# A change to a kernel

A Trainium2 kernel in raw Bass. Each change is traced through the code before it is run; then its result is given, and at the end why.

## The inputs

From the reference program:

~~~python
kernel_name = 'mk_conv_preact_d4_conv_nchw32_ce6e27'
~~~

The reference program's inputs, by name, type and shape:

~~~text
x: float32 [16, 32, 256, 256]
L0_conv_coeff_real: float32 [32, 32, 32, 32]
L0_conv_coeff_imag: float32 [32, 32, 32, 32]
L0_conv_proj: float32 [32, 32]
L1_conv_weights: float32 [4, 256, 256]
L1_conv_conv_w: float32 [32, 128]
L1_conv_conv_b: float32 [32]
L2_conv_w1: float32 [32, 128]
L2_conv_b1: float32 [128]
L2_conv_w2: float32 [128, 288]
L2_conv_b2: float32 [288]
L3_conv_mlp_w: float32 [1, 1]
L3_conv_mlp_b: float32 [1]
L3_conv_conv_w: float32 [32, 64, 1, 1]
L3_conv_conv_b: float32 [32]
L3_conv_convout_w: float32 [32, 2, 7, 7]
L3_conv_convout_b: float32 [32]
~~~

## The kernel

This version passes the check below. Parts that the changes do not touch are left out, as marked.

~~~python
from contextlib import ExitStack
import numpy as np
import concourse.bass as bass
from concourse import mybir
F32 = mybir.dt.float32
ALU = mybir.AluOpType
ACT = mybir.ActivationFunctionType
AX = mybir.AxisListType
P = 128
C = 32
H = W = 256
Q = P // C
# ... lines 13 to 22 left out
    def __init__(self, eng, sem, base=0):
        self.eng, self.sem, self.base, self.n = eng, sem, base, 0
# ... lines 25 to 28 left out
def phase_sem(nc, mem, name):
    handle = nc.alloc_semaphore(name=name)
    mem.sems.append(handle)
    return handle
def wait_alone(eng, sem, value, passed):
    eng.wait_ge(sem, value)
    eng.sem_inc(passed, 1)
# ... lines 36 to 44 left out
def loads(eng, sem, pairs):
    for dst, src in pairs:
        eng.dma_start(dst, src).then_inc(sem, 16)
# ... lines 48 to 57 left out
def setup_phase(nc, top, io, gates, x2_guard, t):
    with Phase(nc) as mem:
        sb = lambda n, s: mem.enter_context(nc.sbuf_tensor(n, s, F32))
# ... lines 61 to 66 left out
        with nc.Block() as block:
            @block.sync
            def _(sp):
                sp.dma_start(raw[:, :, :, :], io["scan_w"].rearrange("d (p l) k -> p d l k", p=P)).then_inc(s["raw"], 16)
                n = 6
                for dst, src, m in ((wd, "conv1_T", 4), (wm, "conv3_T", 2)):
                    for i in range(m):
                        sp.dma_start(dst[:, i, :], bass.AP(io[src].tensor, i * C * C, [[C, C], [0, Q], [1, C]])).then_inc(s["small"], 16)
                for name, src in (("bias1", "conv1_b"), ("bias3", "conv3_b"), ("bias_att", "att_b")):
                    sp.dma_start(t[name][:, :], bass.AP(io[src].tensor, 0, [[1, C], [0, Q], [1, 1]])).then_inc(s["small"], 16)
# ... lines 77 to 91 left out
            def _(dve):
# ... lines 93 to 95 left out
                for k, (dst, src, m) in enumerate(((t["w_dir"], wd, 4), (t["w_mix"], wm, 2))):
                    for i in range(m):
                        dve.tensor_tensor(dst[:, i, :].rearrange("p (o q) -> p o q", q=Q),
                                          src[:, i, :].unsqueeze(2).to_broadcast([P, C, Q]),
                                          t["quarter"][:, :].unsqueeze(1).to_broadcast([P, C, Q]), ALU.mult).then_inc(s["wide"], 1)
# ... lines 101 to 104 left out
            def _(act):
                act.wait_ge(s["raw"], 16)
                act.wait_ge(s["zeroed"], 2)
                for i in range(4):
                    fwd = i % 2 == 0
                    dst = sig[:, i, :, 1:H] if fwd else sig[:, i, :, 0:H - 1]
                    src = raw[:, i, :, 0:H - 1] if fwd else raw[:, i, :, 1:H]
                    last = act.activation(dst, src, ACT.Sigmoid)
                last.then_inc(s["sig"], 1)
def stats_from_rows(nc, top, tag, NB, bn, mask, norm):
    E = NB * C * 2
    with Phase(nc) as mem:
        sb = lambda n, s: mem.enter_context(nc.sbuf_tensor(tag + n, s, F32))
# ... lines 118 to 121 left out
        ps = mem.enter_context(nc.psum_tensor(tag + "ps", [P, E], F32))
# ... lines 123 to 125 left out
        with nc.Block() as block:
            @block.vector
            def _(dve):
# ... lines 129 to 132 left out
                ch.then(dve.tensor_reduce(mg[:, :], ps[:, :].rearrange("p (g e) -> p g e", e=4), AX.X, ALU.add))
                ch.then(dve.tensor_tensor(dev[:, :].rearrange("p (g e) -> p g e", e=4),
                                          mean_i.rearrange("p (g e) -> p g e", e=4),
                                          mg[:, :].unsqueeze(2).to_broadcast([P, NB * G, 4]), ALU.subtract))
# ... lines 137 to 140 left out
                ch.then(dve.tensor_reduce(vg[:, :], ps[:, :].rearrange("p (g e) -> p g e", e=4), AX.X, ALU.add))
                rstd_of(nc, dve, ch, s["root"], s["rooted"], vg[:, :], rg[:, :], tg[:, :])
                for k, v in enumerate((rg, mg)):
                    ch.then(dve.tensor_tensor(spread[:, k, :, :], v[:, :].rearrange("p (b g) -> p b g", g=G),
                                              mask.unsqueeze(1).to_broadcast([P, NB, G]), ALU.mult))
# ... lines 146 to 149 left out
            def _(pe):
                for k in range(2):
                    pe.wait_ge(s["feed"], k + 1)
                    src = mean_i if k == 0 else dev[:, :]
                    for n in range(0, E, 512):
                        m = min(512, E - n)
                        last = nc.tensor.matmul(ps[:, n:n + m], ones[:, :], src[:, n:n + m], start=True, stop=True)
# ... lines 157 to 161 left out
def stats_from_quarters(nc, top, tag, NB, mv, avg_in, avg_out, norm):
    with Phase(nc) as mem:
        sb = lambda n, s: mem.enter_context(nc.sbuf_tensor(tag + n, s, F32))
        dev = sb("dev", [P, NB])
        var, rs, tmp = sb("var", [P, NB]), sb("rs", [P, NB]), sb("tmp", [P, NB])
        ps = mem.enter_context(nc.psum_tensor(tag + "ps", [P, 3, 512], F32))
        s = {n: phase_sem(nc, mem, (tag + n)) for n in ("dve", "mm", "feed", "root", "rooted")}
        with nc.Block() as block:
            @block.vector
            def _(dve):
                ch = Chain(dve, s["dve"])
                dve.wait_ge(s["mm"], 1)
                ch.then(dve.tensor_copy(norm[:, :, 2], ps[:, 0, 0:NB]))
                ch.then(dve.tensor_tensor(dev[:, :], mv[:, :, 0], ps[:, 2, 0:NB], ALU.subtract))
# ... lines 176 to 179 left out
                ch.then(dve.tensor_copy(var[:, :], ps[:, 1, 0:NB]))
# ... lines 181 to 184 left out
            def _(pe):
                nc.tensor.matmul(ps[:, 2, 0:NB], avg_in[:, :], mv[:, :, 0], start=True, stop=True)
                nc.tensor.matmul(ps[:, 0, 0:NB], avg_out[:, :], mv[:, :, 0], start=True, stop=True).then_inc(s["mm"], 1)
                pe.wait_ge(s["feed"], 1)
                nc.tensor.matmul(ps[:, 1, 0:NB], avg_out[:, :], dev[:, :], start=True, stop=True).then_inc(s["mm"], 1)
# ... lines 190 to 195 left out
def spectrum_phase(nc, top, NB, x, io, bn, X):
    with Phase(nc) as mem:
        sb = lambda n, s: mem.enter_context(nc.sbuf_tensor("sp_" + n, s, F32))
# ... lines 199 to 207 left out
        sem = lambda n: phase_sem(nc, mem, ("sp_" + n))
# ... lines 209 to 212 left out
        def pipeline(eng, tile, turn, modes):
            def image(b, first):
                for k in range(NCG):
                    tile(b, k)
                    if k == 1 and not first:
                        modes(b - 1)
                    if k >= 1:
                        turn(b, k - 1)
                    elif not first:
                        turn(b - 1, NCG - 1)
            image(0, True)
            with eng.Fori(1, NB) as b:
                image(b, False)
            turn(NB - 1, NCG - 1)
            modes(NB - 1)
        with nc.Block() as block:
            @block.sync
            def _(sp):
                loads(sp, small, [(fh[:, :, :], io["dft_h"].rearrange("(t p) k -> p t k", p=P)),
                                  (fw[:, :, :, :], io["dft_w"].rearrange("(t p) a k -> p t a k", p=P)), (ident[:, :], io["ident"])])
                with sp.Fori(0, NB) as b:
# ... lines 234 to 241 left out
            def _(pe):
# ... lines 243 to 246 left out
                def tile(b, k):
                    pe.wait_ge(x_full[k], 32 * b + 32)
                    pe.wait_ge(b_copied, b * NCG + k + 1)
                    for m in range(2):
                        for h in range(2):
                            for t in range(2):
                                last = nc.tensor.matmul(psA[64 * t:64 * t + 64, k % 2, m, :].rearrange("p (e w) -> p e w", e=2), fh[:, h, :],
                                                        xin[:, k, h, 4 * m + t:4 * m + t + 3:2, :],
                                                        start=(h == 0), stop=(h == 1), tile_position=(0, 64 * t))
# ... lines 256 to 300 left out
            def _(dve):
                dve.sem_inc(x_free_dve, 4)
                with dve.Fori(0, NB) as b:
# ... lines 304 to 308 left out
def mixing_phase(nc, top, NB, io, X, norm, Y, maps):
# ... lines 310 to 312 left out
    with Phase(nc) as mem:
        sb = lambda n, s: mem.enter_context(nc.sbuf_tensor("mx_" + n, s, F32))
# ... lines 315 to 324 left out
        sem = lambda n: phase_sem(nc, mem, ("mx_" + n))
# ... lines 326 to 329 left out
        with nc.Block() as block:
            @block.sync
            def _(sp):
# ... lines 333 to 338 left out
                with sp.Fori(0, NG // 2) as pair:
# ... lines 340 to 346 left out
            def _(pool):
                pool.memset(zero[:, :], 0.0).then_inc(border, 1)
                pool.wait_ge(border, 1)
                with pool.Fori(0, NB) as b:
# ... lines 351 to 353 left out
            def _(dve):
# ... lines 355 to 360 left out
                with dve.Fori(0, NG // 2) as pair:
                    for u in range(2):
# ... lines 363 to 368 left out
                        dve.tensor_tensor(Xg[:, :, :], X[:, :, bass.ds(g * 64, 64)],
                                          norm[:, :, 0].unsqueeze(2).to_broadcast([P, NB, 64]), ALU.mult).then_inc(spread, 1)
# ... lines 371 to 376 left out
            def _(pe):
# ... lines 378 to 387 left out
                def modes(pair, u):
# ... lines 389 to 391 left out
                    for e in range(4):
                        pe.wait_ge(y_copied, g * 4 + e + 1)
                        for i in range(8):
                            k2 = 8 * e + i
                            W = W3[:, u, k2 // NQ, k2 % NQ, :, :].rearrange("p a o -> p (a o)")
# ... lines 397 to 401 left out
                with pe.Fori(0, NG // 2 - 1) as pair:
# ... lines 403 to 410 left out
            def _(act):
# ... lines 412 to 415 left out
                with act.Fori(0, NG // 2) as pair:
# ... lines 417 to 429 left out
def inverse_phase(nc, top, NB, x, io, Y, x1, bn):
    with Phase(nc) as mem:
        sb = lambda n, s: mem.enter_context(nc.sbuf_tensor("iv_" + n, s, F32))
# ... lines 433 to 439 left out
        sem = lambda n: phase_sem(nc, mem, ("iv_" + n))
        passed = sem("passed")
# ... lines 442 to 446 left out
        with nc.Block() as block:
            @block.sync
            def _(sp):
                loads(sp, small, [(eh[:, :], io["idft_h"]), (fw[:, :, :], io["idft_w"].rearrange("p (a w) -> p a w", a=2))])
                def load_modes(b, u):
                    for a in range(2):
                        for v in range(2):
                            row = (a ^ v) * 32
                            sp.dma_start(Yb[row:row + 32, u, :, v, :], Y[b, a].rearrange("o k l -> k o l")).then_inc(y_full[u], 16)
# ... lines 456 to 465 left out
                if NB > 2:
                    with sp.Fori(1, NB // 2) as pair:
# ... lines 468 to 472 left out
            def _(pool):
                with pool.Fori(0, NB // 2) as pair:
                    for u in range(2):
                        for k in range(NCG):
                            slot = u * NCG + k
                            wait_alone(pool, x_done, (pair * 2 + u) * NCG + k + 1, passed)
# ... lines 479 to 483 left out
            def _(pe):
# ... lines 485 to 495 left out
                def image(b, u, final):
                    pe.wait_ge(z_copied, b * 8 + 10)
                    for op in range(C // 2):
                        pe.wait_ge(added, b * 16 + op + 1)
                        for h in range(2):
                            last = nc.tensor.matmul(psI[:, (2 * op) % 4 + h, :, :].rearrange("p o w -> p (o w)"), Z[:, u, op, h * P:(h + 1) * P],
                                                    fw[:, :, :].rearrange("p o w -> p (o w)"), start=True, stop=True)
                        last.then_inc(i_ready, 1)
                        if op % 2 == 1 and not final:
                            rows(b + 1, 1 - u, op // 2)
                for n in range(8):
                    rows(0, 0, n)
                if NB > 2:
                    with pe.Fori(0, NB // 2 - 1) as pair:
                        for u in range(2):
                            image(pair * 2 + u, u, False)
                for u in range(2):
                    image(NB - 2 + u, u, u == 1)
            @block.scalar
            def _(act):
                act.sem_inc(z_copied, 2)
                with act.Fori(0, NB // 2) as pair:
# ... lines 518 to 524 left out
            def _(dve):
# ... lines 526 to 529 left out
                def image(pair, u):
                    b = pair * 2 + u
                    for k in range(NCG):
                        slot = u * NCG + k
                        dve.wait_ge(x_full[slot], pair * 32 + 32)
                        for i in range(CG // 2):
                            op = k * (CG // 2) + i
                            dve.wait_ge(i_ready, b * 16 + op + 18)
                            bank = (2 * op) % 4
                            xs = xin[:, slot, 2 * i:2 * i + 2, :, :]
                            dve.tensor_tensor(xs, xs, psI[:, bank:bank + 2, :, :].rearrange("p h c w -> p c h w"), ALU.add).then_inc(added, 1)
                        dve.wait_ge(added, b * 16 + (k + 1) * (CG // 2) + 2)
                        for c in range(CG):
                            last = dve.bn_stats(bn[:, b, k * CG + c, :], xin[:, slot, c, :, :])
                        last.then_inc(x_done, 1)
                negate(0, 0)
                if NB > 2:
                    with dve.Fori(0, NB // 2 - 1) as pair:
                        negate(pair, 1)
                        image(pair, 0)
                        negate(pair + 1, 0)
                        image(pair, 1)
                negate(NB // 2 - 1, 1)
                for u in range(2):
                    image(NB // 2 - 1, u)
# ... lines 555 to 568 left out
        last = dve.tensor_tensor_scan(flat(M[:, d, :], r), flat(gate[d], r), flat(S[:, d, :], r), 0.0, ALU.mult, ALU.min)
# ... lines 570 to 574 left out
def mix_directions(nc, ps, S, M, w_pos, w_neg, first, extra=None):
    for k in range(LE // 512):
        e = slice(k * 512, (k + 1) * 512)
        out = ps[:, k, :]
# ... lines 579 to 588 left out
def vertical_phase(nc, top, NB, x1, gates, t, norm, pb):
    with Phase(nc) as mem:
        sb = lambda n, s: mem.enter_context(nc.sbuf_tensor("ve_" + n, s, F32))
        img = sb("img", [P, 2, H, QR])
        xn, gt = sb("xn", [P, 2, LE]), sb("gate", [P, 4, 2, LE])
        S, M = sb("S", [P, 2, 2, LE]), sb("M", [P, 2, 2, LE])
        coef = sb("coef", [P, 2, 3])
        ps = mem.enter_context(nc.psum_tensor("ve_ps", [P, 4, 2, 512], F32))
        sem = lambda n: phase_sem(nc, mem, ("ve_" + n))
        img_full, img_out = [sem(f"img_full{i}") for i in range(2)], [sem(f"img_out{i}") for i in range(2)]
        gate_full = [sem(f"gate_full{i}") for i in range(4)]
        coef_ready, xn_ready, step, mixed, evac = sem("coef_ready"), sem("xn_ready"), sem("step"), sem("mixed"), sem("evac")
# ... lines 601 to 606 left out
        with nc.Block() as block:
            @block.sync
            def _(sp):
# ... lines 610 to 614 left out
                def image(b, u, first, last):
                    for k in range(NCH):
                        sp.wait_ge(step, (b * NCH + k) * 8 + 16)
                        load_gates((k + 3) % 4, (k + 3) % NCH)
                        if not first and k in STORE_AT:
                            sp.wait_ge(evac, b * NCH + 4)
                            move(sp, b - 1, STORE_AT.index(k), 1 - u, True, img_out[1 - u])
                        if not last and k in LOAD_AT:
                            if not first:
                                sp.wait_ge(img_out[1 - u], (b + u) * 32)
                            move(sp, b + 1, LOAD_AT.index(k), 1 - u, False, img_full[1 - u])
# ... lines 626 to 629 left out
                image(0, 0, True, False)
                image(1, 1, False, False)
                if NB > 4:
                    with sp.Fori(1, NB // 2 - 1) as pair:
                        for u in range(2):
                            image(pair * 2 + u, u, False, False)
                image(NB - 2, 0, False, False)
                image(NB - 1, 1, False, True)
                sp.wait_ge(evac, NB * NCH + 4)
# ... lines 639 to 645 left out
            def _(act):
                act.sem_inc(evac, 4)
                def unload(b, u, j):
                    act.wait_ge(mixed, b * NCH + j + 3)
                    act.activation(img[:, u, :, j * LN:(j + 1) * LN].rearrange("p h l -> p l h"),
                                   ps[:, j % 4, :, :].rearrange("p k (l r) -> p (k l) r", r=H), ACT.Copy).then_inc(evac, 1)
                def image(b, u, first):
                    if not first:
                        act.wait_ge(mixed, b * NCH)
                    act.activation(coef[:, u, :], norm[:, b, :], ACT.Copy).then_inc(coef_ready, 1)
                    act.wait_ge(coef_ready, b + 1)
                    act.wait_ge(img_full[u], b * 32 + (64 - 32 * u))
                    for k in range(NCH):
                        act.wait_ge(step, (b * NCH + k) * 8 + 8)
                        act.activation(xn[:, k % 2, :].rearrange("p (l r) -> p l r", r=H),
                                       img[:, u, :, k * LN:(k + 1) * LN].rearrange("p h l -> p l h"),
                                       ACT.Identity, scale=coef[:, u, 0:1], bias=coef[:, u, 1:2]).then_inc(xn_ready, 1)
                        if k >= 2:
                            unload(b, u, k - 2)
                        elif not first:
                            unload(b - 1, 1 - u, NCH - 2 + k)
                image(0, 0, True)
                image(1, 1, False)
                with act.Fori(1, NB // 2) as pair:
                    for u in range(2):
                        image(pair * 2 + u, u, False)
# ... lines 672 to 674 left out
            def _(dve):
                dve.sem_inc(step, 16)
                with dve.Fori(0, NB // 2) as pair:
# ... lines 678 to 685 left out
            def _(pe):
                pe.sem_inc(mixed, 2)
                with pe.Fori(0, NB) as b:
                    for k in range(NCH):
                        n = b * NCH + k
                        pe.wait_ge(step, n * 8 + 24)
                        pe.wait_ge(evac, n + 1)
                        mix_directions(nc, ps[:, k % 4, :, :], S[:, k % 2, :, :], M[:, k % 2, :, :],
                                       t["w_dir"], t["w_neg"], 2).then_inc(mixed, 1)
def horizontal_phase(nc, top, NB, x1, pb, gates, t, norm, x2, mv):
    with Phase(nc) as mem:
        sb = lambda n, s: mem.enter_context(nc.sbuf_tensor("ho_" + n, s, F32))
# ... lines 698 to 700 left out
        S, M = sb("S", [P, 2, 2, LE]), sb("M", [P, 2, 2, LE])
# ... lines 702 to 704 left out
        ps = mem.enter_context(nc.psum_tensor("ho_ps", [P, 4, 2, 512], F32))
        sem = lambda n: phase_sem(nc, mem, ("ho_" + n))
        passed = sem("passed")
# ... lines 708 to 711 left out
        xn_ready, step, mixed, evac, added, stat, agg_done = (sem("xn_ready"), sem("step"), sem("mixed"), sem("evac"), sem("added"), sem("stat"), sem("agg"))
        part = lambda a, b, k: a[b].rearrange("c (q r) w -> (c q) (r w)", q=Q)[:, k * LE:(k + 1) * LE]
        with nc.Block() as block:
            @block.sync
            def _(sp):
# ... lines 717 to 721 left out
                def image(b, first):
                    for k in range(NCH):
                        if first and k % (NCH // GP) == 0:
                            load_gates(k // (NCH // GP))
                        sp.wait_ge(stat, b * NCH + k + 1)
                        sp.dma_start(x_in[:, k % 4, :], part(x1, b, k)).then_inc(x_full[k % 4], 16)
                        sp.wait_ge(mixed, b * NCH + k + 1)
                        sp.dma_start(pb_in[:, k % 2, :, :], pb[b].rearrange("c s q r l -> (c s) q (r l)")[:, :, k * LN * QR:(k + 1) * LN * QR]).then_inc(pb_full[k % 2], 16)
                image(0, True)
                with sp.Fori(1, NB) as b:
                    image(b, False)
            @block.scalar
            def _(act):
                act.sem_inc(evac, 4)
# ... lines 736 to 741 left out
                def rectify(b, k):
# ... lines 743 to 746 left out
                    act.activation(y[:, k % 2, :], ps[:, k % 4, :, :].rearrange("p k n -> p (k n)"), ACT.Relu,
                                   bias=t["bias1"][:, 0:1]).then_inc(evac, 1)
                def image(b, first):
                    act.wait_ge(xn_ready, b * NCH + 1)
                    act.activation(coef[:, :], norm[:, b, :], ACT.Copy).then_inc(coef_ready, 1)
                    act.wait_ge(coef_ready, b + 1)
                    for k in range(NCH):
                        n = b * NCH + k
                        act.wait_ge(x_full[k % 4], b * (4 * NCH) + 16 * (k // 4 + 1))
                        act.wait_ge(step, n * 8 + 8)
                        act.activation(xn[:, k % 2, :], x_in[:, k % 4, :], ACT.Identity,
                                       scale=coef[:, 0:1], bias=coef[:, 1:2]).then_inc(xn_ready, 1)
                        if k >= 3:
                            store(b, k - 3)
                        elif not first:
                            store(b - 1, NCH - 3 + k)
                        if k >= 2:
                            rectify(b, k - 2)
                        elif not first:
                            rectify(b - 1, NCH - 2 + k)
                image(0, True)
                with act.Fori(1, NB) as b:
                    image(b, False)
# ... lines 770 to 776 left out
            def _(dve):
# ... lines 778 to 780 left out
                def add(b, k):
                    m = b * NCH + k
                    dve.wait_ge(evac, m + 5)
# ... lines 784 to 790 left out
                def aggregate(b):
                    wait_alone(dve, stat, b * NCH + NCH + 4, passed)
# ... lines 793 to 795 left out
                def image(b, first):
                    for k in range(NCH):
                        n = b * NCH + k
                        if first and k % (NCH // GP) == 0:
                            dve.wait_ge(gate_full[k // (NCH // GP)], 32)
                        dve.wait_ge(xn_ready, n + 2)
                        dve.wait_ge(mixed, n + 1)
                        scan_chunk(dve, n, xn[:, k % 2, :], [gt[:, d, k * LE:(k + 1) * LE] for d in range(2)],
                                   S[:, k % 2, :, :], M[:, k % 2, :, :], step)
                        if k >= 2:
                            add(b, k - 2)
                        elif not first:
                            add(b - 1, NCH - 2 + k)
                            if k == 1:
                                aggregate(b - 1)
                image(0, True)
                with dve.Fori(1, NB) as b:
                    image(b, False)
                for k in (NCH - 2, NCH - 1):
                    add(NB - 1, k)
                aggregate(NB - 1)
            @block.tensor
            def _(pe):
                pe.sem_inc(mixed, 2)
                with pe.Fori(0, NB) as b:
                    for k in range(NCH):
                        n = b * NCH + k
                        pe.wait_ge(step, n * 8 + 24)
                        pe.wait_ge(pb_full[k % 2], b * (8 * NCH) + 16 * (k // 2 + 1))
                        pe.wait_ge(evac, n + 1)
                        mix_directions(nc, ps[:, k % 4, :, :], S[:, k % 2, :, :], M[:, k % 2, :, :],
                                       t["w_dir"], t["w_neg"], 0, (t["ident"][:, :], pb_in[:, k % 2, :, :].rearrange("p q (r l) -> p r q l", l=QR))).then_inc(mixed, 1)
RT = 4
RE = RT * W
TAPS = 9
def kernels_phase(nc, top, NB, mv, norm, io, kern, shift, mean, avg):
    with Phase(nc) as mem:
        sb = lambda n, s: mem.enter_context(nc.sbuf_tensor("kn_" + n, s, F32))
        w1, b1 = sb("w1", [P, P]), sb("b1", [P, 1])
        w2, b2, ones = sb("w2", [P, C * TAPS]), sb("b2", [1, C * TAPS]), sb("ones", [1, NB])
        w2q, b2q = sb("w2q", [P, TAPS, Q, C]), sb("b2q", [1, TAPS, Q, C])
        turn = sb("turn", [P, P])
        pooled, hid = sb("pooled", [P, NB]), sb("hid", [P, NB])
        rs, total = sb("rs", [P, NB]), sb("total", [P, NB])
        ps = mem.enter_context(nc.psum_tensor("kn_ps", [P, 4, 512], F32))
        s = {n: phase_sem(nc, mem, ("kn_" + n)) for n in ("small", "dve", "pooled", "mm", "hid", "wide")}
        with nc.Block() as block:
            @block.sync
            def _(sp):
                loads(sp, s["small"], [
                    (w1[:, :], bass.AP(io["mlp_w1"].tensor, 0, [[P, C], [0, Q], [1, P]])),
                    (b1[:, :], io["mlp_b1"]), (w2[:, :], io["mlp_w2"]), (b2[:, :], io["mlp_b2"]),
                    (turn[:, :], io["cq_to_qc"]), (avg[0][:, :], io["avg_jc"]), (avg[1][:, :], io["avg_jc_cq"])])
            @block.vector
            def _(dve):
                ch = Chain(dve, s["dve"])
                dve.wait_ge(s["small"], 112)
                dve.memset(ones[:, :], 1.0).then_inc(s["wide"], 1)
                for q in range(Q):
                    for src, dst in ((w2, w2q), (b2, b2q)):
                        dve.tensor_copy(dst[:, :, q, :], src[:, :].rearrange("p (c t) -> p t c", t=TAPS)).then_inc(s["wide"], 1)
                ch.then(dve.tensor_tensor(pooled[:, :], mv[:, :, 0], norm[:, :, 2], ALU.subtract))
                ch.then(dve.scalar_tensor_tensor(pooled[:, :], pooled[:, :], 1.0 / Q, norm[:, :, 0], ALU.mult, ALU.mult))
                dve.sem_inc(s["pooled"], 1)
                dve.wait_ge(s["mm"], 2)
                ch.then(dve.tensor_copy(mean[:, :], ps[:, 1, 0:NB]))
                ch.then(dve.tensor_copy(rs[:, :], ps[:, 2, 0:NB]))
                dve.wait_ge(s["mm"], 3)
                ch.then(dve.tensor_tensor(kern[:, :, :], ps[:, 3, 0:TAPS * NB].rearrange("p (t b) -> p b t", t=TAPS),
                                          rs[:, :].unsqueeze(2).to_broadcast([P, NB, TAPS]), ALU.mult))
                ch.then(dve.tensor_reduce(total[:, :], kern[:, :, :], AX.X, ALU.add))
                ch.then(dve.scalar_tensor_tensor(shift[:, :], total[:, :], -1.0, mean[:, :], ALU.mult, ALU.mult))
                ch.then(dve.tensor_scalar(kern[:, :, 4], kern[:, :, 4], 1.0, None, ALU.add))
            @block.tensor
            def _(pe):
                pe.wait_ge(s["small"], 112)
                pe.wait_ge(s["pooled"], 1)
                nc.tensor.matmul(ps[:, 0, 0:NB], w1[:, :], pooled[:, :], start=True, stop=True).then_inc(s["mm"], 1)
                nc.tensor.matmul(ps[:, 1, 0:NB], turn[:, :], norm[:, :, 2], start=True, stop=True)
                nc.tensor.matmul(ps[:, 2, 0:NB], turn[:, :], norm[:, :, 0], start=True, stop=True).then_inc(s["mm"], 1)
                pe.wait_ge(s["hid"], 1)
                pe.wait_ge(s["wide"], 9)
                for n in range(TAPS):
                    out = ps[:, 3, n * NB:(n + 1) * NB]
                    nc.tensor.matmul(out, w2q[:, n, :, :].rearrange("p q c -> p (q c)"), hid[:, :], start=True, stop=False)
                    last = nc.tensor.matmul(out, b2q[:, n, :, :].rearrange("p q c -> p (q c)"), ones[:, :], start=False, stop=True)
                last.then_inc(s["mm"], 1)
            @block.scalar
# ... lines 884 to 902 stand in the diff
        sem = lambda n: phase_sem(nc, mem, ("dw_" + n))
# ... lines 904 to 941 stand in the diff
                        dve.wait_ge(agg_done, 2 * b + 1)
                    for q in range(Q):
                        last = dve.bn_stats(bns[:, s * Q + q, :], out[:, s % 4, q, :])
                    last.then_inc(stat, 1)
                def aggregate(b):
                    wait_alone(dve, stat, b * NS + NS + 4, passed)
# ... lines 948 to 994 stand in the diff
                for done in o_out:
                    act.sem_inc(done, 64)
                with act.Fori(0, NB // 2) as pair:
                    for u in range(2):
                        b = pair * 2 + u
                        act.wait_ge(evac, b * NS + 2)
# ... lines 1001 to 1007 stand in the diff
                                           ACT.Identity, bias=bias[:, u, :]).then_inc(evac, 1)
                            act.wait_ge(evac, b * NS + s + 3)
                            for j in range(4):
                                dst = bass.AP(x3.tensor, b * (C * HW) + (8 * s + 2 * j) * W, [[HW, C], [QR * W, Q], [1, 512]])
                                act.dma_start(dst, out[C * j:C * j + C, s % 4, :, :]).then_inc(o_out[s % 4], 16)
                for done in o_out:
                    act.wait_ge(done, NB * (16 * NS) + 64)
def gate_phase(nc, top, NB, x3, io, t, norm, fs, maps):
    NT = QR // RT
    with Phase(nc) as mem:
        sb = lambda n, s: mem.enter_context(nc.sbuf_tensor("ga_" + n, s, F32))
        x_in, xn, prod, f = sb("x_in", [P, 4, RE]), sb("xn", [P, 4, RE]), sb("prod", [P, 2, RE]), sb("f", [P, 4, RE])
        rmax, rsum = sb("rmax", [P, 2, RT // 2, W]), sb("rsum", [P, 2, RT // 2, W])
        pmax, psumm, gate = sb("pmax", [P, 2, RE // 4]), sb("psum", [P, 2, RE // 4]), sb("gate", [P, 2, RE // 4])
        coef = sb("coef", [P, 3])
        ca = sb("ca", [2 * C, 2, 512])
        cmT = sb("cmT", [P, 2, Q, QR])
        cm = sb("cm", [P, 2, 2, P])
        psF = mem.enter_context(nc.psum_tensor("ga_psF", [P, 2, 512], F32))
        psT = mem.enter_context(nc.psum_tensor("ga_psT", [P, 2, RT, P], F32))
        psC = mem.enter_context(nc.psum_tensor("ga_psC", [2 * C, 512], F32))
        psM = mem.enter_context(nc.psum_tensor("ga_psM", [P, 2, 2, P], F32))
        sem = lambda n: phase_sem(nc, mem, ("ga_" + n))
        x_full = [sem(f"x_full{i}") for i in range(4)]
        f_out, ca_out = [sem(f"f_out{i}") for i in range(4)], [sem(f"ca_out{i}") for i in range(2)]
        coef_ready, xn_ready, pool_step, sig, gated = sem("coef_ready"), sem("xn_ready"), sem("pool_step"), sem("sig"), sem("gated")
        conved, f_ready, turned, maxed, ca_ready, cm_turned, cm_ready, cm_out = (sem("conved"), sem("f_ready"), sem("turned"), sem("maxed"),
                                                                               sem("ca_ready"), sem("cm_turned"), sem("cm_ready"), sem("cm_out"))
        part = lambda a, b, k: a[b].rearrange("c (q r) w -> (c q) (r w)", q=Q)[:, k * RE:(k + 1) * RE]
        plane = MAPW * 2 * MAPW
        def lagged(b, k, lag, first):
            j = k - lag
            if 0 <= j < NT:
                return b, j
            return (b - 1, NT + j) if j < 0 and not first else None
        def steps(eng, step, flush):
            for k in range(NT):
                step(0, k, True)
            with eng.Fori(1, NB) as b:
                for k in range(NT):
                    step(b, k, False)
            for k in range(NT, NT + flush):
                step(NB - 1, k, False)
        with nc.Block() as block:
            @block.sync
            def _(sp):
                with sp.Fori(0, NB) as b:
                    for k in range(NT):
                        sp.wait_ge(xn_ready, b * NT + k + 1)
                        sp.dma_start(x_in[:, k % 4, :], part(x3, b, k)).then_inc(x_full[k % 4], 16)
            @block.scalar
            def _(act):
                act.sem_inc(xn_ready, 4)
                act.sem_inc(ca_ready, 2)
                act.sem_inc(f_ready, 1)
                act.sem_inc(cm_ready, 1)
                act.sem_inc(sig, 2)
                act.sem_inc(cm_out, 32)
                for out, n in [(o, 16) for o in f_out] + [(o, 32) for o in ca_out]:
                    act.sem_inc(out, n)
                def step(b, k, first):
                    if k == 0:
                        act.wait_ge(xn_ready, b * NT + 4)
                        act.activation(coef[:, :], norm[:, b, :], ACT.Copy).then_inc(coef_ready, 1)
                        act.wait_ge(coef_ready, b + 1)
                    if k < NT:
                        act.wait_ge(x_full[k % 4], b * (4 * NT) + 16 * (k // 4 + 1))
                        act.wait_ge(conved, b * NT + k + 1)
                        act.activation(xn[:, k % 4, :], x_in[:, k % 4, :], ACT.Identity,
                                       scale=coef[:, 0:1], bias=coef[:, 1:2]).then_inc(xn_ready, 1)
                    at = lagged(b, k, 1, first)
                    if at:
                        m, j = at[0] * NT + at[1], at[1]
                        act.wait_ge(pool_step, 5 * m + 5)
                        act.wait_ge(gated, m + 1)
                        act.activation(gate[:, j % 2, :], psumm[:, j % 2, :], ACT.Sigmoid,
                                       scale=t["mlp"][:, 0:1], bias=t["mlp"][:, 1:2]).then_inc(sig, 1)
                    at = lagged(b, k, 3, first)
                    if at:
                        m, j = at[0] * NT + at[1], at[1]
                        act.wait_ge(conved, m + 5)
# ... lines 1089 to 1120 left out
            def _(dve):
                dve.sem_inc(gated, 2)
                dve.sem_inc(maxed, 1)
                def step(b, k, first):
# ... lines 1125 to 1141 left out
                    if at:
                        m, j = at[0] * NT + at[1], at[1]
                        dve.wait_ge(sig, m + 3)
                        dve.wait_ge(conved, m + 3)
                        for e in range(2):
                            src = xn[:, j % 4, :].rearrange("p (r e w) -> p r e w", e=2, w=W)[:, :, e, :]
                            dst = prod[:, j % 2, :].rearrange("p (r e w) -> p r e w", e=2, w=W)[:, :, e, :]
                            g = gate[:, j % 2, :].rearrange("p (r w) -> p r w", r=RT // 2).unsqueeze(3).to_broadcast([P, RT // 2, W // 2, 2])
                            last = dve.tensor_tensor(dst.rearrange("p r (w f) -> p r w f", f=2), src.rearrange("p r (w f) -> p r w f", f=2), g, ALU.mult)
# ... lines 1151 to 1163 left out
            def _(pe):
                pe.sem_inc(conved, 4)
                pe.sem_inc(turned, 1)
                pe.sem_inc(cm_turned, 1)
                def step(b, k, first):
                    if k < NT:
# ... lines 1170 to 1175 left out
                        last.then_inc(conved, 1)
                    at = lagged(b, k, 1, first)
                    if at:
# ... lines 1179 to 1185 left out
                        for h in range(2):
                            last = nc.tensor.matmul(psC[h * C:(h + 1) * C, :], t["chan_mean"][:, :], f[:, j % 4, h * 512:(h + 1) * 512],
                                                    start=True, stop=True, tile_position=(0, h * C))
# ... lines 1189 to 1198 left out
def attention_phase(nc, top, NB, x3, io, t, fs, maps, y):
# ... lines 1200 to 1203 left out
    with Phase(nc) as mem:
        sb = lambda n, s: mem.enter_context(nc.sbuf_tensor("at_" + n, s, F32))
# ... lines 1206 to 1209 left out
        ps = mem.enter_context(nc.psum_tensor("at_ps", [P, 2, 4, 512], F32))
        sem = lambda n: phase_sem(nc, mem, ("at_" + n))
        zeroed, small, widened, conved, sig, scaled, done = sem("zeroed"), sem("small"), sem("widened"), sem("conved"), sem("sig"), sem("scaled"), sem("done")
# ... lines 1213 to 1216 left out
        with nc.Block() as block:
            @block.sync
            def _(sp):
# ... lines 1220 to 1229 left out
                with sp.Fori(0, NB) as b:
                    for k in range(NT):
                        sp.wait_ge(conved, b * NT + k + 1)
# ... lines 1233 to 1241 left out
            def _(pe):
                pe.wait_ge(widened, 4)
                pe.sem_inc(conved, 4)
                with pe.Fori(0, NB) as b:
                    for k in range(NT):
                        pe.wait_ge(r_full[k % 4], b * (32 * NT) + 128 * (k // 4 + 1))
                        pe.wait_ge(sig, b * NT + k + 1)
                        for h in range(4):
                            for p in range(4):
                                last = nc.tensor.matmul(ps[:, k % 2, h, :].rearrange("p (r w) -> p r w", w=W), w[:, p, :],
                                                        rows[:, k % 4, 2 * h:2 * h + 2, 2 * p:2 * p + W], start=(p == 0), stop=(p == 3))
                        last.then_inc(conved, 1)
            @block.scalar
            def _(act):
# ... lines 1256 to 1261 left out
                def image(b, first):
                    for k in range(NT):
                        if k >= 1:
                            store(b, k - 1)
                        elif not first:
                            store(b - 1, NT - 1)
                        act.wait_ge(conved, b * NT + k + 5)
                        act.wait_ge(scaled, b * NT + k + 1)
                        act.activation(a[:, k % 2, :], ps[:, k % 2, :, :].rearrange("p h n -> p (h n)"), ACT.Sigmoid,
                                       bias=t["bias_att"][:, 0:1]).then_inc(sig, 1)
                image(0, True)
                with act.Fori(1, NB) as b:
                    image(b, False)
# ... lines 1275 to 1278 left out
            def _(dve):
                dve.memset(wa[:, :, :], 0.0).then_inc(zeroed, 1)
                dve.wait_ge(small, 16 * 29)
                for p in range(4):
                    dve.tensor_tensor(w[:, p, :].rearrange("p (o q) -> p o q", q=Q), wa[:, p, :].unsqueeze(2).to_broadcast([P, C, Q]),
                                      quarter[:, :].unsqueeze(1).to_broadcast([P, C, Q]), ALU.mult).then_inc(widened, 1)
                dve.sem_inc(scaled, 2)
                with dve.Fori(0, NB) as b:
# ... lines 1287 to 1293 left out
def program(nc, NB, io, y, upto=9):
# ... lines 1295 to 1303 left out
    with ExitStack() as top:
# ... lines 1305 to 1334 left out
        with ExitStack() as dyn:
            kern = dyn.enter_context(nc.sbuf_tensor("kern", [P, NB, TAPS], F32))
# ... lines 1337 to 1347 left out
def constants():
# ... lines 1349 to 1355 left out
    out = {
# ... lines 1357 to 1359 left out
        "idft_w": np.kron(np.eye(2), inv_w),
        "ident": np.eye(P),
# ... lines 1362 to 1368 left out
        "eye_qc": np.concatenate([np.eye(C)] * Q),
# ... lines 1370 to 1395 left out
    NB = arrays["x"].shape[0]
# ... lines 1397 to 1400 left out
~~~

## The check

Each version is built for the chip and then run in the instruction-level simulator with its race detector on. The run must end, and the outputs must be finite and agree with the reference within bounds. A version can fail by a data race, a semaphore race, a deadlock, NaN or inf, wrong values, a read of memory that it has not written, or a refusal by the build. The simulator fills memory that was never written with NaN and refuses most reads of bytes that still belong to an earlier tile.

## Change 1, to the kernel above

~~~diff
--- before.py
+++ after.py
@@ -884,19 +884,19 @@
             def _(act):
                 act.wait_ge(s["mm"], 1)
                 act.activation(hid[:, :], ps[:, 0, 0:NB], ACT.Relu, bias=b1[:, 0:1]).then_inc(s["hid"], 1)
-RD = 16
+RD = 8
 ND = QR // RD
-SD = RD // 8
+SLOTS = 2
 PITCH = 264
 COL = 4
 def depthwise_phase(nc, top, NB, x2, kern, shift, mean, io, x3, mv):
-    NS = ND * SD
+    NS = ND
     with Phase(nc) as mem:
         sb = lambda n, s: mem.enter_context(nc.sbuf_tensor("dw_" + n, s, F32))
-        tile = sb("tile", [P, ND, RD + 2, PITCH])
+        tile = sb("tile", [P, SLOTS, RD + 2, PITCH])
         out = sb("out", [P, 4, Q, 512])
         eye = sb("eye", [P, C])
-        diag = sb("diag", [P, 2, TAPS, C])
+        diag = sb("diag", [P, TAPS, C])
         bias = sb("bias", [P, 2, 1])
         bns, agg = sb("bns", [P, NS * Q, 6]), sb("agg", [P, 2])
         ps = mem.enter_context(nc.psum_tensor("dw_ps", [P, 2, Q, 512], F32))
@@ -904,38 +904,44 @@
         passed, pe_passed = sem("passed"), sem("pe_passed")
         small, diag_ready, padded, conved, evac, stat = sem("small"), sem("diag_ready"), sem("padded"), sem("conved"), sem("evac"), sem("stat")
         agg_done, bias_ready = sem("agg"), sem("bias_ready")
-        t_full, o_out = [sem(f"t_full{i}") for i in range(ND)], [sem(f"o_out{i}") for i in range(4)]
+        t_full, o_out = [sem(f"t_full{i}") for i in range(SLOTS)], [sem(f"o_out{i}") for i in range(4)]
         with nc.Block() as block:
             @block.sync
             def _(sp):
                 loads(sp, small, [(eye[:, :], io["eye_qc"])])
                 with sp.Fori(0, NB) as b:
                     for k in range(ND):
-                        sp.wait_ge(conved, b * NS + (k + 1) * SD)
+                        sp.wait_ge(conved, b * NS + k + 1)
                         for q in range(Q):
                             r0 = 1 if (q, k) == (0, 0) else 0
                             r1 = RD + 1 if (q, k) == (Q - 1, ND - 1) else RD + 2
                             src = bass.AP(x2.tensor, (b * C * HW) + W + (q * QR + k * RD + r0 - 1) * W,
                                           [[HW, C], [W, r1 - r0], [1, W]])
-                            sp.dma_start(tile[C * q:C * q + C, k, r0:r1, COL:COL + W], src).then_inc(t_full[k], 16)
+                            sp.dma_start(tile[C * q:C * q + C, k % SLOTS, r0:r1, COL:COL + W], src).then_inc(t_full[k % SLOTS], 16)
             @block.vector
             def _(dve):
                 dve.wait_ge(small, 16)
                 dve.sem_inc(stat, 4)
                 dve.sem_inc(agg_done, 1)
-                def weigh(b, u):
-                    dve.wait_ge(conved, b * NS + 1)
-                    dve.tensor_tensor(diag[:, u, :, :], eye[:, :].unsqueeze(1).to_broadcast([P, TAPS, C]),
+                def weigh(b):
+                    wait_alone(dve, conved, b * NS + SLOTS, passed)
+                    dve.tensor_tensor(diag[:, :, :], eye[:, :].unsqueeze(1).to_broadcast([P, TAPS, C]),
                                       kern[:, b, :].unsqueeze(2).to_broadcast([P, TAPS, C]), ALU.mult).then_inc(diag_ready, 1)
                 def pad(b, k):
-                    wait_alone(dve, conved, b * NS + (k + 1) * SD, passed)
+                    u = k % SLOTS
+                    wait_alone(dve, conved, b * NS + k + 1, passed)
                     m = mean[:, bass.ds(b, 1)]
+                    edges = [tile[:, u, :, COL - 1:COL + W + 1:W + 1]]
+                    fill = [m.unsqueeze(2).to_broadcast([P, RD + 2, 2])]
                     if k == 0:
-                        dve.tensor_copy(tile[0:C, 0, 0, COL:COL + W], m[0:C, :].to_broadcast([C, W])).then_inc(padded, 1)
+                        edges.append(tile[0:C, u, 0, COL:COL + W])
+                        fill.append(m[0:C, :].to_broadcast([C, W]))
                     if k == ND - 1:
-                        dve.tensor_copy(tile[P - C:P, k, RD + 1, COL:COL + W], m[P - C:P, :].to_broadcast([C, W])).then_inc(padded, 1)
-                    sides = tile[:, k, :, COL - 1:COL + W + 1:W + 1]
-                    dve.tensor_copy(sides, m.unsqueeze(2).to_broadcast([P, RD + 2, 2])).then_inc(padded, 1)
+                        edges.append(tile[P - C:P, u, RD + 1, COL:COL + W])
+                        fill.append(m[P - C:P, :].to_broadcast([C, W]))
+                    for edge, value in zip(edges, fill):
+                        last = dve.tensor_copy(edge, value)
+                    last.then_inc(padded, 1)
                 def count(b, s):
                     dve.wait_ge(evac, b * NS + s + 3)
                     if s == 0:
@@ -948,47 +954,36 @@
                     dve.bn_aggr(agg[:, :], bns[:, :, :].rearrange("p n s -> p (n s)")).then_inc(agg_done, 1)
                     dve.wait_ge(agg_done, 2 * b + 2)
                     dve.tensor_copy(mv[:, b, :], agg[:, :]).then_inc(agg_done, 1)
-                def image(b, u, last):
+                with dve.Fori(0, NB) as b:
+                    weigh(b)
+                    for k in range(SLOTS):
+                        pad(b, k)
                     for k in range(ND):
-                        if k < 2:
-                            pad(b, k + 2)
-                        elif not last:
-                            if k == 2:
-                                weigh(b + 1, 1 - u)
-                            pad(b + 1, k - 2)
-                        for s in range(SD):
-                            count(b, k * SD + s)
+                        count(b, k)
+                        if k + SLOTS < ND:
+                            pad(b, k + SLOTS)
                     aggregate(b)
-                weigh(0, 0)
-                for k in range(2):
-                    pad(0, k)
-                with dve.Fori(0, NB // 2 - 1) as pair:
-                    for u in range(2):
-                        image(pair * 2 + u, u, False)
-                for u in range(2):
-                    image(NB - 2 + u, u, u == 1)
             @block.tensor
             def _(pe):
-                pe.sem_inc(conved, NS)
-                with pe.Fori(0, NB // 2) as pair:
-                    for u in range(2):
-                        b = pair * 2 + u
-                        pe.wait_ge(diag_ready, b + 1)
-                        for k in range(ND):
-                            pe.wait_ge(t_full[k], b * (16 * Q) + 16 * Q)
-                            pe.wait_ge(padded, b * (ND + 2) + (ND + 2 if k == ND - 1 else k + 2))
-                            for s in range(SD):
-                                wait_alone(pe, evac, b * NS + k * SD + s + 1, pe_passed)
-                                for n in range(TAPS):
-                                    dy, dx = n // 3, n % 3
-                                    for j in range(4):
-                                        for q in range(Q):
-                                            row = 8 * s + 2 * j + dy
-                                            last = nc.tensor.matmul(ps[C * j:C * j + C, s, q, :].rearrange("p (r w) -> p r w", w=W),
-                                                                    diag[C * q:C * q + C, u, n, :],
-                                                                    tile[C * q:C * q + C, k, row:row + 2, COL - 1 + dx:COL - 1 + dx + W],
-                                                                    start=(n == 0), stop=(n == TAPS - 1), tile_position=(C * q, C * j))
-                                last.then_inc(conved, 1)
+                pe.sem_inc(conved, SLOTS)
+                with pe.Fori(0, NB) as b:
+                    wait_alone(pe, diag_ready, b + 1, pe_passed)
+                    with pe.Fori(0, ND // SLOTS) as two:
+                        for u in range(SLOTS):
+                            n = b * ND + two * SLOTS + u
+                            pe.wait_ge(t_full[u], b * (16 * Q * ND // SLOTS) + two * (16 * Q) + 16 * Q)
+                            pe.wait_ge(padded, b * ND + two * SLOTS + (u + 1))
+                            wait_alone(pe, evac, n + 1, pe_passed)
+                            for tap in range(TAPS):
+                                dy, dx = tap // 3, tap % 3
+                                for j in range(4):
+                                    for q in range(Q):
+                                        row = 2 * j + dy
+                                        last = nc.tensor.matmul(ps[C * j:C * j + C, u, q, :].rearrange("p (r w) -> p r w", w=W),
+                                                                diag[C * q:C * q + C, tap, :],
+                                                                tile[C * q:C * q + C, u, row:row + 2, COL - 1 + dx:COL - 1 + dx + W],
+                                                                start=(tap == 0), stop=(tap == TAPS - 1), tile_position=(C * q, C * j))
+                            last.then_inc(conved, 1)
             @block.scalar
             def _(act):
                 act.sem_inc(evac, 2)
@@ -1001,7 +996,7 @@
                         act.activation(bias[:, u, :], shift[:, bass.ds(b, 1)], ACT.Copy).then_inc(bias_ready, 1)
                         act.wait_ge(bias_ready, b + 1)
                         for s in range(NS):
-                            act.wait_ge(conved, b * NS + NS + s + 1)
+                            act.wait_ge(conved, b * NS + SLOTS + s + 1)
                             act.wait_ge(o_out[s % 4], b * (16 * NS) + 64 * (s // 4 + 1))
                             act.wait_ge(stat, b * NS + s + 1)
                             act.activation(out[:, s % 4, :, :].rearrange("p q n -> p (q n)"), ps[:, s % 2, :, :].rearrange("p q n -> p (q n)"),
~~~

### Trace

1. The diff, in its order.
- Constants: `RD` 16 to 8, so `ND` = 64 // 8 = 8 (`QR` = 64, as the store's row arithmetic uses it); `SD` goes and `SLOTS = 2` comes; `NS = ND` = 8, where it was 4 * 2 = 8.
- SBUF: `tile` [P, 2, 10, 264] for [P, 4, 18, 264]; `diag` loses its double buffer. `t_full` has 2 semaphores instead of 4.
- SP: wait threshold `b * NS + k + 1`, destination slot `k % SLOTS`.
- DVE: `weigh(b)` waits on `conved`; `pad` makes one increment of `padded` instead of one per copy; the loop runs one image per trip.
- PE: `conved` seeded with 2; a nested loop `two`; thresholds on `t_full`, `padded` and `evac`; PSUM half `u`.
- ACT: `conved` threshold `b * NS + SLOTS + s + 1`.

2. Load against the slot's readers. With n = 8b + k, `conved` equals 2 plus finished chunks. SP waits for n + 1, hence n - 1 finished chunks, 0..n-2. For n = 0 and 1 the seed of 2 is enough. For n = 2 the wait is 3, chunk 0 done, slot 0. For n = 8 (b = 1, k = 0) it is 9, 7 chunks, 0..6, and slot 0 was last read by chunk 6. For b = 1, k = 7, n = 15 needs 14 chunks, 0..13, and slot 1 was last read by 13. Parity carries over images because 8 is even.

3. `t_full`. Each chunk has Q = 4 DMAs of 16, so 64. Each slot takes 4 chunks an image, 256. PE waits for `b * 256 + two * 64 + 64`: 64 first, 256 for k = 6, 320 for the next image's k = 0. Can a later chunk's early engine increments fill the count? The Trainium skill's DMA page warns that two DMAs in flight on one semaphore can pass an intermediate count. The four DMAs of one chunk are waited for in full, and the next four on that semaphore are issued only after `conved` shows the chunk finished, which PE reached only after that full wait. No mixed generations.

4. `padded`. `for edge, value in zip(...)` ends with `last.then_inc(padded, 1)`, so 8 per image. PE waits for `b * ND + two * SLOTS + (u + 1)` = n + 1: k = 0 gives 1, k = 7 gives 8, b = 1 k = 0 gives 9. Is an earlier copy of the same pad covered by the last one's increment? Both are DVE instructions; the VectorE queue is strict FIFO and the next op does not start until the pipe empties, as the vector page puts it. A held instruction only starts later. A later copy's completion therefore follows the earlier one's, as `count` uses when its fourth `bn_stats` stands for four. For k = 0 the copies write columns 3 and 260 and then row 0, columns 4..259; no byte is shared and neither reads the other.

5. Pads against other accesses of the slot. `pad(b, k)` waits for `b * NS + k + 1`, the same n - 1 chunks. Row 0 of partitions 0..31 in slot 0 is padded for k = 0, while the DMA for q = 0, k = 0 begins at `r0 = 1`; the DMA for k = 2 overwrites row 0, after chunk 0, which PE ran after `padded` reached 1. In the next image `pad(b + 1, 0)` writes row 0 after chunk 6, whose DMA PE had waited for. Row 9 of partitions 96..127 in slot 1 is padded for k = 7, with `r1 = RD + 1 = 9` keeping the DMA off it; the following image's k = 1 load comes after chunk 7. Ordered both ways through PE.

6. Shapes. `COL - 1:COL + W + 1:W + 1` is 3:261:257, two columns, matching [P, 10, 2]. PE reads `row:row + 2` with row = 2j + dy, at most 8, so up to row 9 of 10. Columns run 3 + dx to 258 + dx, at most 260; all written by load or pad. No unwritten byte is read. The source row is q * 64 + 8k + r0 - 1 plus the guard row's `W`; for q = 3, k = 7 it spans 247..255, nine rows for tile rows 0..8. The unchanged store puts chunk s at rows 8s + 2j, which matches chunk k = s.

7. `diag` single-buffered: can PE still read it when `weigh(b)` writes? `wait_alone(dve, conved, b * NS + SLOTS, passed)` needs 8b finished chunks, the whole of image b - 1. PE takes `diag_ready` at b + 1 before image b. Closed both ways. `eye` was waited for through `small`; the last dimension of the operands is [P, 9, 32] in all three.

8. PSUM. PE waits for `evac` at n + 1; seeded with 2, that is chunk n - 2 evacuated, the user of the same four banks. ACT waits for `conved` at 8b + 2 + s + 1, exactly n + 1 chunks, and reads `s % 2` = u. While it reads one half PE writes the other. Row tile q always writes bank 4u + q, and different j are different column quadrants, so two row tiles never share a bank. `start` falls on tap 0 of each group, in its own bank and quadrant.

9. Does DVE's shorter lookahead close a cycle? Trip b = 0: weigh, pads 0 and 1, then `count(0, 0)` waits for `evac` 3, which needs chunk 0, already fed. Pad 2 waits for `conved` 3, chunk 0. `count(0, 1)` needs chunk 1, padded. Pad 3 needs chunk 1. Middle: count 4 needs chunk 4, padded after count 2. Last pad 7 comes after count 5; counts 6 and 7 follow. ACT's `stat` wait n + 1 with a seed of 4 needs n - 3 counts, always behind. `aggregate` waits for stat 8b + 12, which is 4 + 8(b + 1). `weigh(1)` then needs 8 chunks, and count 7 already implied them. SP depends on `conved` alone. No circular wait.

10. `agg_done`: seed 1 and two per image; `count` at s = 0 waits for 2b + 1. The order of aggregate and the next count is kept. `o_out` and `bias` lines on ACT keep their form; the stores wait on `evac` s + 3.

11. Build side. SBUF falls. Operands keep partition starts 0, 32, 64, 96 with their tile positions. The new form is a nested `pe.Fori` whose waits combine two loop values, `b * ND + two * SLOTS + (u + 1)`; memory operands inside stay static. Whether hidden lines 13 to 22 define a clashing `SLOTS`, or another phase uses `SD`, cannot be seen; no printed line does.

12. Weighing. No fault was met in counts, slots, shapes or banks. The riskiest new access is DMA and pad reuse of two slots across the image boundary, closed by `sp.wait_ge(conved, b * NS + k + 1)` for the DMA and `wait_alone(dve, conved, b * NS + k + 1, passed)` for the pad, with the seed `pe.sem_inc(conved, SLOTS)`. The second is the single `diag`, closed by the wait in `weigh`. The residual risk lies in the nested register expressions. The forecast is that the version passes.

Verdict before the run: it passes the check (chance of passing: 88 in 100).

### Result

The version passed the check. It also gave the right result on a Trainium2 chip.

## Why change 1 passed

A near version failed with a data race:

~~~text
RaceCondition: Single-core race (core 0)
READ(dw_tile) without proper synchronization with prior op WRITE(dw_tile) which is DVE instruction #6409, but this READ is only synchronized with DVE instructions through #6408.
Prior Instruction I-8736 : DVE TensorCopy out=[dt.float32@dw_tile_set+511900:[[5280, 32], [1, 256]]] in=[dt.float32@mean_set:R[DVE_tmp_8741][[16, 32], [0, 256]]]  update:S[dw_padded]++1
[cut]
~~~

From that version to this one:

~~~diff
--- before.py
+++ after.py
@@ -940,7 +940,7 @@
                         edges.append(tile[P - C:P, u, RD + 1, COL:COL + W])
                         fill.append(m[P - C:P, :].to_broadcast([C, W]))
-                    dve.tensor_copy(edges[0], fill[0]).then_inc(padded, 1)
-                    if k in (0, ND - 1):
-                        dve.tensor_copy(edges[1], fill[1]).then_inc(padded, 1)
+                    for edge, value in zip(edges, fill):
+                        last = dve.tensor_copy(edge, value)
+                    last.then_inc(padded, 1)
                 def count(b, s):
                     dve.wait_ge(evac, b * NS + s + 3)
@@ -968,10 +968,10 @@
                 pe.sem_inc(conved, SLOTS)
                 with pe.Fori(0, NB) as b:
-                    pe.wait_ge(diag_ready, b + 1)
+                    wait_alone(pe, diag_ready, b + 1, pe_passed)
                     with pe.Fori(0, ND // SLOTS) as two:
                         for u in range(SLOTS):
                             n = b * ND + two * SLOTS + u
                             pe.wait_ge(t_full[u], b * (16 * Q * ND // SLOTS) + two * (16 * Q) + 16 * Q)
-                            pe.wait_ge(padded, b * (ND + 2) + two * SLOTS + (u + 2))
+                            pe.wait_ge(padded, b * ND + two * SLOTS + (u + 1))
                             wait_alone(pe, evac, n + 1, pe_passed)
                             for tap in range(TAPS):
~~~

The easiest place to break is the last chunk of an image. There `pad` makes two copies, the side columns and then row `RD + 1` of partitions 96 to 127, and PE must wait for both. The near version incremented `padded` once per copy, 10 an image, while PE waited for `b * (ND + 2) + two * SLOTS + (u + 2)`. Chunk 0 waits for 2 and chunk 6 for 8, both exact. Chunk 7 waits for 9, but its second copy brings the tenth.

The message names that write: 511900 = 96 * 5280 + 2640 + 9 * 264 + 4, which is partition 96, slot 1, row 9, column 4. The READ is ordered with DVE only through #6408, one short of #6409. The reading instruction is cut, so it is likely a matmul of chunk 7.

Here `last.then_inc(padded, 1)` gives one increment per pad, on its last copy, and PE waits for `b * ND + two * SLOTS + (u + 1)`, which is n + 1 for every chunk. The rule is from the code: the threshold must equal the increments made once that chunk's last copy is done. The earlier copy is covered by DVE's order; a skill page gives VectorE a strict FIFO queue. The kernel before the change had the two-copy count right through its special case `ND + 2 if k == ND - 1`.

The trace in hindsight. The forecast was right. Step 4 decided it, by counting 8 increments an image against waits of 1 to 8 and asking whether the last copy's increment stands for the earlier one.

One reason in step 4 is false: "the next op does not start until the pipe empties". The vector page adds that an op that is not held starts earlier. By its model the second copy of chunk 7 is held, since its start quadrant changes from 0 to 3. That of chunk 0 stays in quadrant 0 and rests on the FIFO alone.

The pass settles step 11's doubt: the build accepts the nested loop and its waits on two loop values.

To carry over. When a producer's copies per chunk vary and the consumer's wait becomes one linear formula, compute the threshold for the chunk with the extra copy at the end of the image, and check which copy carries the increment.
